# A change to a kernel

A Trainium2 kernel in raw Bass. Each change is traced through the code before it is run; then its result is given, and at the end why.

## The inputs

The reference program's inputs, by name, type and shape:

~~~text
x: float32 [2, 1024, 256]
ctx_768: float32 [2, 77, 192]
L0_attn_W_in: float32 [2064, 256]
L0_attn_b_in: float32 [2064]
L0_attn_in_ln_w: float32 [256]
L0_attn_in_ln_b: float32 [256]
L0_attn_W_out: float32 [256, 512]
L0_attn_out_ln_w: float32 [256]
L0_attn_out_ln_b: float32 [256]
L0_attn_smear_factor: float32 [16]
L0_attn_log_scale: float32 [16]
L0_xattn_Wq: float32 [256, 1024]
L0_xattn_Wk: float32 [192, 1024]
L0_xattn_Wv: float32 [192, 1024]
L0_xattn_Wout: float32 [1024, 256]
L0_xattn_bout: float32 [256]
L0_ffn_gate_w: bfloat16 [32, 256]
L0_ffn_bias: float32 [32]
L0_ffn_W1: bfloat16 [32, 256, 128]
L0_ffn_W3: bfloat16 [32, 256, 128]
L0_ffn_W2: bfloat16 [32, 128, 256]
L0_ffn_sw1: bfloat16 [128, 256]
L0_ffn_sw3: bfloat16 [128, 256]
L0_ffn_sw2: bfloat16 [256, 128]
L1_attn_Wq: float32 [256, 1024]
L1_attn_Wk: float32 [256, 256]
L1_attn_Wv: float32 [256, 256]
L1_attn_Wo: float32 [1024, 256]
L1_xattn_Wq: float32 [256, 256]
L1_xattn_bq: float32 [256]
L1_xattn_Wkv: float32 [512, 192]
L1_xattn_bkv: float32 [512]
L1_xattn_Wo: float32 [256, 256]
L1_xattn_bo: float32 [256]
L1_ffn_Ws1: float32 [256, 128]
L1_ffn_Ws2: float32 [128, 256]
L1_ffn_W1: float32 [8, 256, 128]
L1_ffn_W2: float32 [8, 128, 256]
L1_ffn_Wr: float32 [256, 8]
L2_attn_Wq: float32 [256, 256]
L2_attn_Wk: float32 [256, 256]
L2_attn_Wv: float32 [256, 256]
L2_attn_Wo: float32 [256, 256]
L2_xattn_Wq: float32 [256, 256]
L2_xattn_Wk: float32 [256, 192]
L2_xattn_Wv: float32 [256, 192]
L2_xattn_Wo: float32 [256, 256]
L2_xattn_bo: float32 [256]
L2_ffn_prototypes: float32 [32, 256]
L2_ffn_B: float32 [32, 16, 256]
L2_ffn_A: float32 [32, 256, 16]
L2_ffn_bias: float32 [32, 256]
L2_ffn_temp: float32 []
L3_attn_W_dq: float32 [128, 256]
L3_attn_W_uq: float32 [256, 128]
L3_attn_W_dkv: float32 [128, 256]
L3_attn_W_uk: float32 [256, 128]
L3_attn_W_uv: float32 [256, 128]
L3_attn_W_o: float32 [256, 256]
L3_xattn_g_x: float32 [256]
L3_xattn_b_x: float32 [256]
L3_xattn_g_c: float32 [192]
L3_xattn_b_c: float32 [192]
L3_xattn_Wq: float32 [256, 1024]
L3_xattn_Wk: float32 [192, 1024]
L3_xattn_Wv: float32 [192, 1024]
L3_xattn_Wo: float32 [1024, 256]
L3_ffn_ln_scale: float32 [256]
L3_ffn_ln_bias: float32 [256]
L3_ffn_attn_w: float32 [256, 256]
L3_ffn_attn_b: float32 [256]
L3_ffn_gate_w: float32 [8, 256]
L3_ffn_w1: float32 [8, 256, 1024]
L3_ffn_b1: float32 [8, 1024]
L3_ffn_w2: float32 [8, 1024, 256]
L3_ffn_b2: float32 [8, 256]
L3_ffn_next_w: float32 [256, 256]
L3_ffn_next_b: float32 [256]
~~~

## The kernel

This version passes the check below. Parts that the changes do not touch are left out, as marked.

~~~python
from contextlib import ExitStack, contextmanager
import concourse.bass as bass
from concourse import mybir
F32 = mybir.dt.float32
BF16 = mybir.dt.bfloat16
ALU = mybir.AluOpType
ACT = mybir.ActivationFunctionType
AX = mybir.AxisListType
P = 128
D = 256
DC = D // P
B, T = 2, 1024
N = B * T
NT = N // P
TB = T // P
M = 77
CTX = 192
# ... lines 18 to 33 left out
    def __init__(self, eng, sem, n, turn):
        self.eng, self.sem, self.n, self.turn, self.at = eng, sem, n, turn, 0
# ... lines 36 to 39 left out
    def value(self, at=None):
        return self.turn * self.n + (self.at if at is None else at)
    def wait(self, at=None):
# ... lines 43 to 45 left out
class Phase:
    def __init__(self, k, name):
        self.k, self.name, self.ctx, self.sems, self.s = k, name, ExitStack(), [], {}
    def sb(self, name, shape, dt=F32):
        return self.ctx.enter_context(self.k.nc.sbuf_tensor(f"{self.name}_{name}", shape, dt))
    def sem(self, name):
        s = self.k.nc.alloc_semaphore(f"{self.name}_{name}")
        self.sems.append(s)
        return s
# ... lines 55 to 66 left out
    def __init__(self, ph, x_in, x_out, xt_out, bias=None, pre=None):
        self.ph, self.x_in, self.x_out, self.xt_out, self.bias, self.pre = ph, x_in, x_out, xt_out, bias, pre
        k = ph.k
        self.y = k.ps[:, 2:4, :].rearrange("p b (t d) -> p (b t) d", d=D)
        self.y_of = lambda g: self.y
        self.own_y = True
        self.by_head = None
        self.tp = k.ps[:, 4:6, :]
        self.xin = ph.sb("xin", [P, GT, D])
        self.r = ph.sb("r", [P, GT, D])
        self.stats = ph.sb("stats", [P, GT, 6])
        self.mv = ph.sb("mv", [P, GT, 2])
        self.ve = ph.sb("ve", [P, GT])
        self.gap = ph.sb("gap", [P, 1])
        self.sd = ph.sb("sd", [P, GT])
        self.rs = ph.sb("rs", [P, GT])
        self.xn = ph.sb("xn", [P, GT, D])
        self.xts = ph.sb("xts", [P, DC, GN])
        ph.sems_of("y_ready xin_ld r_done chain ve_ready sd_ready xn_ready xn_turned xts_ready x_st xt_st")
        self.norms = 2 if pre else 1
        self.n_chain = (self.norms - 1) * (3 * GT + 3) + (bias is not None) + 2 * GT + 1
    def load(self, sp, g):
        ph = self.ph
# ... lines 90 to 92 left out
        ph = self.ph
# ... lines 94 to 102 left out
    def _norm(self, dve, ch, g, n, src, dst, done=None):
        ph = self.ph
# ... lines 105 to 125 left out
        ph = self.ph
# ... lines 127 to 153 left out
        ph = self.ph
# ... lines 155 to 162 left out
        ph = self.ph
# ... lines 164 to 253 left out
    def __init__(self, tiles, scores, mask_at, maxima, exps, turns, values, group, first, last):
        self.tiles, self.scores, self.mask_at, self.maxima, self.exps = tiles, scores, mask_at, maxima, exps
        self.turns, self.values, self.group, self.first, self.last = turns, values, group, first, last
# ... lines 257 to 283 left out
def attention(k, name, units, heads, dk, dh, qt, kt, v_all, o_all, kv_of=1, n_keys=N, key_rows=P):
    nc = k.nc
    cross = units[0].mask_at is None
    HB = min(2, heads)
    turns = heads // HB
    U = len(units)
# ... lines 290 to 293 left out
    before = [sum(len(u.turns) for u in units[:i]) for i in range(U + 1)]
    G = before[-1]
    OG = units[-1].group + 1
    per = units[0].per
    with Phase(k, name) as ph:
        nslot = HB if small else 1
        qs = ph.sb("q", [kd, nslot, kc, N])
        ks = ph.sb("k", [kd, nslot, kc, n_keys])
# ... lines 302 to 304 left out
        nmax = ph.sb("nmax", [P, 2, GT])
# ... lines 306 to 310 left out
        S = [k.ps[:, 0:2, :].rearrange("p b c -> p (b c)"), k.ps[:, 2:4, :].rearrange("p b c -> p (b c)")]
        TP = [k.ps[:, 4, :], k.ps[:, 5, :]]
        O = [k.ps[:, 6, :], k.ps[:, 7, :]]
        steps = [(p, u) for p in range(HB) for u in range(U)]
        W = HB * U
        def groups_before(n):
            return (n // U) * G + before[n % U]
        with nc.Block() as block:
# ... lines 319 to 343 left out
            def _(pe):
                pe.sem_inc(ph.s["values"], W)
                with times(pe, turns) as t:
# ... lines 347 to 363 left out
                    def turn(n):
# ... lines 365 to 368 left out
                        for a, group in enumerate(u.turns):
                            pe.wait_ge(ph.s["moved"], t * (HB * G) + g0 + a + 1)
                            for src, rows, dst in group:
                                at = dst % 512
# ... lines 373 to 414 left out
            def _(dve):
                dve.sem_inc(ph.s["moved"], 2)
                dve.sem_inc(ph.s["normed"], 2)
                with times(dve, turns) as t:
                    base = t * W
                    def maximum(n):
# ... lines 421 to 423 left out
                        if cross:
                            w = u.maxima[0][1]
                            src = S[n % 2][:, 0:GT * u.step].rearrange("p (j c) -> p j c", j=GT)[:, :, 0:w]
# ... lines 427 to 430 left out
                    def move(n):
# ... lines 432 to 435 left out
                        for a, group in enumerate(u.turns):
                            dve.wait_ge(ph.s["turned"], t * (HB * G) + g0 + a + 1)
                            rows = group[0][1]
                            lo, w = group[0][2], len(group) * P
                            dve.tensor_copy(pt[0:rows, n % 2, lo:lo + w], TP[(g0 + a) % 2][0:rows, 0:w]).then_inc(ph.s["moved"], 1)
                    def norm(n):
# ... lines 442 to 449 left out
                        dve.wait_ge(ph.s["recips"], t * (HB * OG) + og + 1)
                        tile0 = u.tiles[-1] - per + 1
                        src = O[og % 2][:, 0:per * dh].rearrange("p (t d) -> p t d", d=dh)
                        h = t * HB + p
                        dst = o_all[:, tile0:tile0 + per, ds(h * dh, dh)]
                        dve.tensor_tensor(dst, src, rsum[:, og % 2, :, None].to_broadcast([P, per, dh]), ALU.mult).then_inc(ph.s["normed"], 1)
# ... lines 456 to 458 left out
                            maximum(n + 1)
                        move(n)
                        if n:
                            norm(n - 1)
# ... lines 463 to 475 stand in the diff
    def __init__(self, turn, batch, q0, heads, firsts, merge, units):
        self.turn, self.batch, self.q0, self.heads = turn, batch, q0, heads
        self.firsts, self.merge, self.units = firsts, merge, units
class First:
    def __init__(self, p, tile, n, step, key, w, chunk, masked):
        self.p, self.tile, self.n, self.step, self.key, self.w, self.chunk, self.masked = p, tile, n, step, key, w, chunk, masked
class Second:
# ... lines 483 to 490 stand in the diff
        self.merges = [sum(st.merge for st in steps[:s]) for s in range(len(steps) + 1)]
    def maxima(self, s):
        n = len(self.steps[s].firsts)
        return [("max", s, i) for i in range(n)] + [("turn", s, n)]
    def lay(self, PR, C, ones):
        S = len(self.steps)
        items, beside = [], [[[] for _ in range(PR + 2)] for _ in self.units]
        def add(what):
            items.append(what)
            return len(items) - 1
        before = [add(it) for s in range(self.lead) for it in self.maxima(s)]
# ... lines 502 to 510 stand in the diff
                w = QC - self.units[n][1].off
                after_ = self.units[n + 1][1] if n + 1 < len(self.units) else None
                w1 = QC - after_.off if after_ else 0
                parts += [(n, k, 2 * C * w1) for k in range(PR)] + [(n, PR, 4 * w)] + ([(n, PR + 1, 4 * w)] if ones else [])
            total, done, spent, all_cost = sum(p[2] for p in parts), 0, 0, sum(cost)
            for n, k, c in parts:
# ... lines 517 to 538 stand in the diff
    for t in range(H // G):
        for b in range(B):
            for c in range(T // QC):
                firsts = [First(p, 0, gq, P, 0, M, 0, False) for p in range(G)]
                steps.append(Step(t, b, c * QC, range(t * G, (t + 1) * G), firsts, False, [Second(0, b, 0, False, True, True)]))
    return Plan(steps, M, M, 4, 2, 4)
def packed_attention(k, name, plan, G, stack, q, kk, v_all, o_t, kv_of=1, q_pos=None, k_pos=None, gate=None):
    nc = k.nc
    dh = stack.dh
    MR = P // G
    own_sums = dh < MR
    C = len(stack.rows)
    R = stack.m_row
    GQ = QC // P
    KR = plan.key_rows
    KH = G if kv_of == 1 else 1
    steps, units = plan.steps, plan.units
    S, U = len(steps), len(units)
    PR = G // 2
    GB = T // QC
    LEAD, INV, SPR = plan.lead, plan.invert_at, plan.spread_at
# ... lines 560 to 571 stand in the diff
    def parts_of(s):
        return 2 if pairs and len(steps[s].units) % 2 == 0 and all(u.off == 0 for u in steps[s].units[0:2]) else 1
    y_full = [16 * sum(parts_of(j) for j in range(s % KEEP, s + 1, KEEP)) for s in range(S)]
# ... lines 575 to 582 stand in the diff
        o_raw = ph.sb("o_raw", [P, RAW, QC])
        sums = None if own_sums else ph.sb("sums", [P, 2, QC])
        ones = None if own_sums else ph.sb("ones", [P, SR])
        y_col, r_col = ph.sb("y_col", [P, 2, KEEP, YC]), ph.sb("r_col", [P, KEEP, YC])
        r_row = ph.sb("r_row", [P, KEEP, QC])
        spread = ph.sb("spread", [P, P])
        ph.sems_of("cleared zeroed k_filled q_filled a_done maxed merged split b_done exps values evac recips loading gated c_ld joined")
        ld = [ph.sem(f"ld{i}") for i in range(LOADS)]
# ... lines 591 to 601 stand in the diff
        with nc.Block() as block:
            @block.sync
            def _(sp):
# ... lines 605 to 623 stand in the diff
                        for g in range(GB):
                            rows = q_pos[h0:h0 + G, :, b * T + g * QC:b * T + (g + 1) * QC]
                            sp.dma_start(qs[99:102, slot, 0, g, :, :], rows.rearrange("h r n -> r h n")).then_inc(ld[slot], 16)
                        sp.dma_start(ks[96:99, slot, :, 0, :], k_pos[h0:h0 + G, :, b * T:(b + 1) * T].rearrange("h r n -> r h n")).then_inc(ld[slot], 16)
                def maximum_rows(s):
# ... lines 629 to 634 stand in the diff
                    load(tb)
                for s in range(S):
                    maximum_rows(s)
                    tb = (s - LEAD - 1) // 2 + LOADS
                    if s >= LEAD and s % 2 and tb < TBS:
                        load(tb)
# ... lines 641 to 647 stand in the diff
                    pool.wait_ge(s_["cleared"], 1)
                    pool.memset(ones[:], 1.0).then_inc(s_["cleared"], 1)
                pool.wait_ge(s_["cleared"], n_clear)
                for n in range(S + INV - 1):
                    if n < S:
                        s, st = n, steps[n]
                        pool.wait_ge(s_["evac"], EV * (s + 1))
                        if own_sums:
                            pool.dma_start(y_col[:, 0, s % KEEP, :], o_raw[dh:P:MR, s % RAW, :]).then_inc(y_ld[s % KEEP], 16)
                        for half in range(0 if own_sums else parts_of(s)):
                            pool.dma_start(y_col[:, half, s % KEEP, :], sums[half * G * SR:(half + 1) * G * SR:SR, s % 2, :]).then_inc(y_ld[s % KEEP], 16)
                        if gate is not None:
                            b0 = st.batch * T + st.q0
                            raw = o_raw[:, s % RAW, :]
                            pool.tensor_tensor(raw, raw, gate[:, st.turn, b0:b0 + QC], ALU.mult).then_inc(s_["gated"], 1)
                    s = n - INV + 1
                    if s >= 0:
                        pool.wait_ge(s_["recips"], s + 1)
                        pool.dma_start(r_row[0:G, s % KEEP, :], r_col[:, s % KEEP, :]).then_inc(r_ld[s % KEEP], 16)
            @block.tensor
            def _(pe):
                def item(a):
# ... lines 670 to 683 stand in the diff
                                            ks[0:stack.max_rows, slot, f.p if KH > 1 else 0, 0, f.key:f.key + f.w], start=True, stop=not f.masked)
                        if f.masked:
                            ins = pe.matmul(sa[:, f.w - P:f.w], k.ident_b[:], k.mask[:], start=False, stop=True)
                    elif what == "turn":
                        pe.wait_ge(s_["maxed"], a)
                        if st.merge:
# ... lines 690 to 696 stand in the diff
                def scores(n, pr):
                    s, u = units[n]
# ... lines 699 to 716 stand in the diff
                    w = QC - u.off
                    pe.wait_ge(s_["exps"], PR * (n + 1))
                    if u.first and s >= NX:
                        pe.wait_ge(s_["evac"], EV * (s - NX + 1))
                    for p, h in enumerate(steps[s].heads):
# ... lines 722 to 725 left out
                def totals(n):
# ... lines 727 to 731 left out
                    for m in range(n - halves + 1, n + 1):
                        u, w = units[m][1], QC - units[m][1].off
                        half = (m - n0) % halves
                        for p in range(G):
                            r0 = (half * G + p) * SR
# ... lines 737 to 760 left out
            def _(act):
                def evacuate(s):
                    act.wait_ge(s_["values"], plan.first_unit[s + 1])
                    if s >= RAW:
                        act.wait_ge(s_["maxed"], spread_of[s - RAW])
                    act.activation(o_raw[:, s % RAW, :], X[s % 2], ACT.Copy).then_inc(s_["evac"], 1)
# ... lines 767 to 772 left out
                for n, (s, u) in enumerate(units):
# ... lines 774 to 776 left out
                    for pr in range(PR):
                        x = n * PR + pr
                        act.wait_ge(s_["b_done"], x + 1)
                        act.activation(probs[0:KR, n % SLOTS, 2 * pr:2 * pr + 2, 0:w], SB[x % 2][:, :, 0:w], ACT.Exp).then_inc(s_["exps"], 1)
                    if u.first and s:
                        evacuate(s - 1)
                evacuate(S - 1)
            @block.vector
            def _(dve):
# ... lines 786 to 804 stand in the diff
                    else:
                        b0 = st.batch * T + st.q0
                        dve.wait_ge(s_["gated"] if gate is not None else s_["evac"], s + 1 if gate is not None else EV * s + 1)
                        dve.tensor_tensor(o_t[:, st.turn, b0:b0 + QC], sa, o_raw[:, s % RAW, :], ALU.mult).then_inc(s_["maxed"], 1)
                def invert(s):
                    dve.wait_ge(y_ld[s % KEEP], y_full[s])
                    y = y_col[:, 0, s % KEEP, :]
                    if parts_of(s) == 2:
                        dve.tensor_tensor(y, y, y_col[:, 1, s % KEEP, :], ALU.add).then_inc(s_["joined"], 1)
# ... lines 814 to 820 stand in the diff
                    item(a)
                for n in range(U):
                    for part in beside[n]:
                        for a in part:
# ... lines 825 to 831 left out
def project_columns(k, name, o_t, FC, wo, x_in, x_out, xt_out, bias=None, pre=None):
    nc = k.nc
    with Phase(k, name) as ph:
# ... lines 835 to 839 left out
        n_ld = 16 * (1 + (bias is not None) + 2 * bool(pre))
# ... lines 841 to 881 left out
def turn_out(k, name, o_t, dh, MR, x_in, x_out, xt_out):
    nc = k.nc
    FC = o_t.shape[1]
# ... lines 885 to 920 left out
def project_out(k, name, o_all, F, wo, x_in, x_out, xt_out, bias=None, pre=None, gate=None):
    nc = k.nc
    FC = F // P
# ... lines 924 to 931 left out
        n_ld = 16 * ((wo is not None) + (bias is not None) + 2 * bool(pre))
# ... lines 933 to 1090 left out
def l0_self_attention(k, x_in, x_out, xt_out):
    nc, a = k.nc, k.a
    H, E = 16, 512
    DH = E // H
    EC = E // P
    HPC = P // DH
    norm_columns(k, "l0n", x_in, k.xnt, a["L0_attn_in_ln_w"], a["L0_attn_in_ln_b"])
    qt, kt = halves_of(k, "l0_q", E), halves_of(k, "l0_k", E)
    q_pos, k_pos = k.dram("l0_q_pos", [H, 3, N], F16), k.dram("l0_k_pos", [H, 3, N], F16)
    with ExitStack() as keep:
        v_all = keep.enter_context(nc.sbuf_tensor("l0_v_all", [P, NT, E], F32))
        gate = keep.enter_context(nc.sbuf_tensor("l0_gate", [P, EC, N], F32))
        with Phase(k, "l0p") as ph:
# ... lines 1104 to 1111 left out
            st = ph.sb("st", [P, 2, T])
# ... lines 1113 to 1128 left out
            with nc.Block() as block:
# ... lines 1130 to 1224 left out
                def _(dve):
# ... lines 1226 to 1233 left out
                    with dve.Fori(0, B) as b:
                        done = b * DONE
                        dve.wait_ge(ph.s["sig_ready"], b + 1)
                        dve.tensor_tensor_scan(pos[:], ones[:], sig[:], 0.0, ALU.mult, ALU.add).then_inc(ph.s["pos_ready"], 1)
                        dve.wait_ge(ph.s["pos_ready"], b + 1)
                        dve.wait_ge(ph.s["pos_st"], 32 * b)
                        parts = Count(dve, ph.s["pos_parts"], 6, b)
                        left = pos[:]
                        for i in range(3):
                            parts.step(dve.tensor_copy(pp[:, i, :], left))
                            if i < 2:
                                parts.wait()
                                parts.step(dve.tensor_tensor(rest[:, i, :], left, pp[:, i, :], ALU.subtract))
                                left = rest[:, i, :]
                            parts.wait()
# ... lines 1249 to 1255 left out
                        for c in range(EC):
# ... lines 1257 to 1261 left out
                            dve.scalar_tensor_tensor(out=st[:, c % 2, 1:T], in0=kraw[:, 0:T - 1], scalar=sg[:, 0, c:c + 1],
                                                     in1=st[:, c % 2, 1:T], op0=ALU.mult, op1=ALU.add).then_inc(ph.s["k_ready"], 1)
                            dve.wait_ge(ph.s["k_hi"], b * EC + c + 1)
                            dve.tensor_tensor(los[:, c % 2, :], st[:, c % 2, :], his[:, c % 2, :], ALU.subtract).then_inc(ph.s["lo_done"], 1)
                        for j in range(TB):
# ... lines 1267 to 1273 stand in the diff
        self.head = head
        self.parts, self.kind, self.scale, self.bias, self.dsts, self.n_dst, self.dst, self.needs = \
            parts, kind, scale, bias, dsts, n_dst, dst, needs
def column_parts(w, xs, c):
    return [(h * 512, 512, [(w[:, d, c * P:(c + 1) * P], xs[:, d, h * 512:(h + 1) * 512]) for d in range(w.shape[1])])
# ... lines 1279 to 1282 left out
def project_in(k, ph, xt, xs, jobs, loads, rope=None, split=False):
    nc = k.nc
    NJ = len(jobs)
    assert NJ % 2 == 0
    st = ph.sb("st", [P, 2, T])
    tmp = ph.sb("tmp", [P, 4, T]) if rope else None
    freed = [ph.sem("freed0"), ph.sem("freed1")]
    stored = [ph.sem("stored0"), ph.sem("stored1")]
    his, los = (ph.sb("his", [P, 2, T], F16), ph.sb("los", [P, 2, T], F16)) if split else (None, None)
    ph.sems_of("storing hi_done lo_done w_ld x_ld jobs_done staged kept rows_done mults rotated rstored")
    slot = [k.ps[:, 0:2, :].rearrange("p b c -> p (b c)"), k.ps[:, 2:4, :].rearrange("p b c -> p (b c)")]
    stores = [j for j in range(NJ) if jobs[j].kind == "store"]
    keeps = [j for j in range(NJ) if jobs[j].kind == "keep"]
    firsts = [j for j in range(NJ) if jobs[j].kind == "first"]
    rows = [j for j in range(NJ) if jobs[j].kind == "rows"]
    R = len(firsts)
    out_of = [[sum(jobs[i].n_dst for i in range(j) if i % 2 == s and jobs[i].kind == "store") for j in range(NJ + 1)] for s in range(2)]
    with nc.Block() as block:
# ... lines 1301 to 1342 left out
        def _(act):
            act.wait_ge(ph.s["w_ld"], 16 * len(loads))
            with act.Fori(0, B) as b:
                for j, job in enumerate(jobs):
# ... lines 1347 to 1365 left out
                    else:
                        F = job.parts[0][1]
                        src = slot[j % 2].rearrange("p (t f) -> p t f", f=F)
                        if job.head:
                            src = slot[j % 2].rearrange("p (t h r) -> p t h r", h=F // job.head, r=job.head)
# ... lines 1371 to 1417 left out
def l1_self_attention(k, x_in, x_out, xt_out):
    nc, a = k.nc, k.a
    H, KV, DH = 16, 4, 64
    HF = DH // 2
    FQ, FK = H * DH, KV * DH
    qt, kt = halves_of(k, "l1_q", FQ), halves_of(k, "l1_k", FK)
    with ExitStack() as keep:
        v_all = keep.enter_context(nc.sbuf_tensor("l1_v_all", [P, NT, FK], F32))
        with Phase(k, "l1p") as ph:
# ... lines 1427 to 1439 left out
            for j in range(0, TB, 4):
                jobs.append(Job(row_parts(w, xs, FQ + FK, FK, j), "rows", dst=lambda b, j=j: v_all[:, ds(b * TB + j, 4), :]))
            project_in(k, ph, k.xt, xs, jobs,
                       [(w[:, :, 0:FQ], weight_rows(a["L1_attn_Wq"])), (w[:, :, FQ:FQ + FK], weight_rows(a["L1_attn_Wk"])),
# ... lines 1444 to 1450 stand in the diff
    qt, kt = k.dram("l2_qt", [1, D, N]), k.dram("l2_kt", [1, D, N])
    with ExitStack() as keep:
        v_all = keep.enter_context(nc.sbuf_tensor("l2_v_all", [P, NT, D], F32))
        o_all = keep.enter_context(nc.sbuf_tensor("l2_o_all", [P, NT, D], F32))
# ... lines 1455 to 1463 left out
def l3_self_attention(k, x_in, x_out, xt_out):
    nc, a = k.nc, k.a
    H, DH = 16, 16
    qt, kt = halves_of(k, "l3_q", D), halves_of(k, "l3_k", D)
    with ExitStack() as keep:
        MR = 2 * DH
        v_all = keep.enter_context(nc.sbuf_tensor("l3_v_all", [P, NT, H * MR], F32))
        o_t = keep.enter_context(nc.sbuf_tensor("l3_o_t", [P, H * MR // P, N], F32))
# ... lines 1472 to 1474 left out
        with Phase(k, "l3e") as ph:
# ... lines 1476 to 1480 left out
            with nc.Block() as block:
# ... lines 1482 to 1502 left out
                def _(act):
                    for n, (dst, src) in enumerate(((inner[:], k.ps[:, 0, 0:P]), (v_eff[:, 0, :], k.ps[:, 1, 0:D]), (k_eff[:, 0, :], k.ps[:, 2, 0:D]))):
                        act.wait_ge(ph.s["prod"], n + 1)
                        act.activation(dst, src, ACT.Copy).then_inc(ph.s["copied"], 1)
                    act.wait_ge(ph.s["copied"], 3)
        with Phase(k, "l3p") as ph:
# ... lines 1509 to 1512 left out
            low, latent = lat[:, 0:1, :], lat[:, 1:2, :]
            jobs = [Job(column_parts(w, xs, c), "keep", dst=lat[:, c, :]) for c in range(2)]
            jobs += [Job(column_parts(uq, low, c), "store", scale=DH ** -0.5, dsts=to_halves(qt, c), n_dst=2, needs=2) for c in range(2)]
            jobs += [Job(column_parts(k_eff, latent, c), "store", dsts=to_halves(kt, c), n_dst=2, needs=2) for c in range(2)]
# ... lines 1517 to 1523 stand in the diff
    FC = F // P
    CR = CTX - P
    NM = B * M
    W = min(F, 512)
    with Phase(k, name) as ph:
# ... lines 1529 to 1533 left out
        st = ph.sb("st", [P, FC, NM])
# ... lines 1535 to 1539 left out
        else:
            rows = ph.sb("rows", [M, B, CTX])
# ... lines 1542 to 1652 left out
def cross_attention(k, name, H, DH, x_in, x_out, xt_out, xq, wq, wk, wv, wo, scale, bq=None, bk=None, bv=None, bo=None,
                    norm=None, shared_keys=False):
    nc = k.nc
    F = H * DH
    FC = F // P
    stack = None if shared_keys else {16: STACK_16, 64: STACK_64}[DH]
    if stack:
        qt = halves_of(k, f"{name}_q", F)
        kt = {part: k.dram(f"{name}_k_{part}", [F, B * M], F16) for part in "hl"}
    else:
        qt, kt = k.dram(f"{name}_qt", [H, DH, N]), k.dram(f"{name}_kt", [H, DH, B * M])
    with ExitStack() as keep:
        G = 4 if DH <= 32 else 2
        FV = H * P // G if stack else F
        v_all = keep.enter_context(nc.sbuf_tensor(f"{name}_v_all", [P, B, FV], F32))
        if stack:
            o_t = keep.enter_context(nc.sbuf_tensor(f"{name}_o_t", [P, FV // P, N], F32))
        else:
            o_all = keep.enter_context(nc.sbuf_tensor(f"{name}_o_all", [P, NT, F], F32))
# ... lines 1672 to 1697 left out
def l0_cross_attention(k, x_in, x_out, xt_out):
    a = k.a
    H, DH = 8, 128
# ... lines 1701 to 1745 left out
        before = ph.sb("before", [P, P])
        ones = ph.sb("ones", [P, P])
        sc, sel, mask = ph.sb("sc", [P, NT, E]), ph.sb("sel", [P, NT, E]), ph.sb("mask", [P, NT, E])
# ... lines 1749 to 1755 left out
        place = k.ps[:, 1, :].rearrange("p (t e) -> p t e", e=E)
# ... lines 1757 to 1897 left out
        LEAD = 2
# ... lines 1899 to 1998 left out
                    def add(i):
                        s, g = i // NG, i % NG
                        dve.wait_ge(ph.s["y_done"], NG * e + i + 1 + 2 * NG)
                        dve.wait_ge(ph.s["added"], NG * e + max(i + 2 - 1, 0))
                        for j in range(GT):
                            t = g * GT + j
                            ins = dve.scalar_tensor_tensor(out=acc[:, t, :], in0=Y[i % 2][:, j, :], scalar=gates[:, t, ds(e + s, 1)],
                                                           in1=acc[:, t, :], op0=ALU.mult, op1=ALU.add)
                        ins.then_inc(ph.s["added"], 1)
# ... lines 2008 to 2042 left out
        mask = ph.sb("mask", [P, NT, E])
# ... lines 2044 to 2131 left out
    E, R = 32, 16
# ... lines 2133 to 2318 left out
class Kernel:
    def __init__(self, nc, a):
        self.nc, self.a = nc, a
        self.ps = nc.alloc_psum_tensor("ps", [P, 8, 512], F32)
        self.ident = nc.alloc_sbuf_tensor("ident", [P, P], F32)
        self.ident_b = nc.alloc_sbuf_tensor("ident_b", [P, P], BF16)
        self.mask = nc.alloc_sbuf_tensor("mask", [P, P], BF16)
        self.mask_t = nc.alloc_sbuf_tensor("mask_t", [P, P], BF16)
        self.x = [self.dram("x0", [N, D]), self.dram("x1", [N, D])]
        self.xt = self.dram("xt", [D, N])
        self.xnt = self.dram("xnt", [D, N])
# ... lines 2330 to 2365 left out
    def rows(v, n=P):
# ... lines 2367 to 2463 left out
~~~

## The check

Each version is built for the chip and then run in the instruction-level simulator with its race detector on. The run must end, and the outputs must be finite and agree with the reference within bounds. A version can fail by a data race, a semaphore race, a deadlock, NaN or inf, wrong values, a read of memory that it has not written, or a refusal by the build. The simulator fills memory that was never written with NaN and refuses most reads of bytes that still belong to an earlier tile.

## Change 1, to the kernel above

~~~diff
--- before.py
+++ after.py
@@ -463,13 +463,17 @@
                     norm(W - 1)
 F16 = mybir.dt.float16
 class Stack:
-    def __init__(self, dh, q_parts, k_parts, rows, max_rows, m0, m_row, m_chunk, q_fill=1.0):
+    def __init__(self, dh, q_parts, k_parts, rows, max_rows, m0, m_row, m_chunk, q_fill=1.0, halved=False, paired=False):
         self.dh, self.q_parts, self.k_parts, self.rows, self.max_rows = dh, q_parts, k_parts, rows, max_rows
         self.m0, self.m_row, self.m_chunk, self.q_fill = m0, m_row, m_chunk, q_fill
+        self.halved, self.paired = halved, paired
 STACK_32 = Stack(32, [(0, 0, "h"), (0, 32, "h"), (0, 64, "l")], [(0, 0, "h"), (0, 32, "l"), (0, 64, "h")], [104], 102, 96, 102, 0)
+TILED_32 = Stack(32, STACK_32.q_parts, STACK_32.k_parts, [104], 38, 96, 102, 0, paired=True)
+TILED_16 = Stack(16, [(0, 0, "h"), (0, 16, "h"), (0, 32, "l")], [(0, 0, "h"), (0, 16, "l"), (0, 32, "h")], [64], 48, 32, 48, 0, q_fill=0.0, halved=True, paired=True)
 STACK_16 = Stack(16, [(0, 0, "h"), (0, 16, "h"), (0, 32, "l"), (0, 48, "l")], [(0, 0, "h"), (0, 16, "l"), (0, 32, "h"), (0, 48, "l")],
                  [128], 126, 64, 126, 0, q_fill=0.0)
 STACK_64 = Stack(64, [(0, 0, "h"), (0, 64, "h"), (1, 0, "l")], [(0, 0, "h"), (0, 64, "l"), (1, 0, "h")], [128, 128], 128, 64, 126, 1, q_fill=0.0)
+TILED_64 = Stack(64, STACK_64.q_parts, STACK_64.k_parts, [128, 128], 64, 64, 126, 1, q_fill=0.0, paired=True)
 QC = 512
 HALF = P // 2
 class Step:
@@ -483,8 +487,8 @@
     def __init__(self, key, vb, off, masked, first, last):
         self.key, self.vb, self.off, self.masked, self.first, self.last = key, vb, off, masked, first, last
 class Plan:
-    def __init__(self, steps, key_rows, n_keys, lead, invert_at, spread_at):
-        self.steps, self.key_rows, self.n_keys = steps, key_rows, n_keys
+    def __init__(self, steps, key_rows, n_keys, lead, invert_at, spread_at, paired=False):
+        self.steps, self.key_rows, self.n_keys, self.paired = steps, key_rows, n_keys, paired
         self.lead, self.invert_at, self.spread_at = lead, invert_at, spread_at
         self.units = [(s, u) for s, st in enumerate(steps) for u in st.units]
         self.first_unit = [sum(len(st.units) for st in steps[:s]) for s in range(len(steps) + 1)]
@@ -502,9 +506,15 @@
         for s, st in enumerate(self.steps):
             todo = self.maxima(s + self.lead) if s + self.lead < S else []
             cost = [0.15 + st.firsts[0].w / 900 if it[0] == "max" else 0.7 for it in todo]
+            if self.paired:
+                n_max = len(todo) // 2 * 2
+                todo = [todo[i:i + 2] for i in range(0, n_max, 2)] + [[it] for it in todo[n_max:]]
+                cost = [0.3 + st.firsts[0].w / 450] * (n_max // 2) + [0.7] * (len(todo) - n_max // 2)
+            else:
+                todo = [[it] for it in todo]
             if s >= self.spread_at:
                 at = len(todo) * 2 // 5
-                todo.insert(at, ("spread", s - self.spread_at, 0))
+                todo.insert(at, [("spread", s - self.spread_at, 0)])
                 cost.insert(at, 0.8)
             parts = []
             for n in range(self.first_unit[s], self.first_unit[s + 1]):
@@ -517,22 +527,23 @@
                 done += c
                 while todo and (spent + cost[0] / 2) * total <= done * all_cost:
                     spent += cost.pop(0)
-                    beside[n][k].append(add(todo.pop(0)))
-            for it in todo:
-                beside[parts[-1][0]][parts[-1][1]].append(add(it))
+                    beside[n][k] += [add(it) for it in todo.pop(0)]
+            for group in todo:
+                beside[parts[-1][0]][parts[-1][1]] += [add(it) for it in group]
         rest = [add(("spread", s, 0)) for s in range(S - self.spread_at, S)]
         return items, before, beside, rest
-def causal_plan(H, G):
+def causal_plan(H, G, paired=False):
     gq = QC // P
     steps = []
     for t in range(H // G):
         for b in range(B):
             for c in range(T // QC):
+                order = [(p + e, i) for p in range(0, G, 2) for i in range(gq) for e in range(2)] if paired else [(p, i) for p in range(G) for i in range(gq)]
                 firsts = [First(p, i, 1, w, d * QC, w, d, d == c)
-                          for d in range(c + 1) for p in range(G) for i in range(gq) for w in [QC if d < c else (i + 1) * P]]
+                          for d in range(c + 1) for p, i in order for w in [QC if d < c else (i + 1) * P]]
                 units = [Second(j * P, b * TB + j, max(0, j * P - c * QC), j >= c * gq, j == 0, j == (c + 1) * gq - 1) for j in range((c + 1) * gq)]
                 steps.append(Step(t, b, c * QC, range(t * G, (t + 1) * G), firsts, c > 0, units))
-    return Plan(steps, P, T, 2, 1, 2)
+    return Plan(steps, P, T, 2, 1, 2, paired)
 def context_plan(H, G):
     gq = QC // P
     steps = []
@@ -560,12 +571,17 @@
     pairs = not own_sums and G == 2
     SR = P // 4
     SLOTS = 4 if pairs else 3
-    LOADS = LEAD // 2 + 2
+    LOADS = 2 if stack.paired and not stack.halved else LEAD // 2 + 2
     KEEP = SPR + 1
     RAW = SPR + 2
     TBS = S // 2
     YC = G * QC // P
-    n_ld = len(stack.q_parts) * GB + len(stack.k_parts) + (GB + 1 if q_pos is not None else 0)
+    paired, halved = stack.paired, stack.halved
+    apart = paired and not halved
+    HB = 2 if halved else 1
+    n_ld = HB * (len(stack.q_parts) * GB + len(stack.k_parts)) + (GB + 1 if q_pos is not None else 0)
+    n_first = 2 * (GB + 1) * (2 if q_pos is not None else 1)
+    NSA = 3 if paired and own_sums else 2
     items, before, beside, rest = plan.lay(PR, C, not own_sums)
     turned_at = {s: a + 1 for a, (what, s, i) in enumerate(items) if what == "turn"}
     spread_of = {s: a + 1 for a, (what, s, i) in enumerate(items) if what == "spread"}
@@ -575,8 +591,11 @@
     join = [sum(parts_of(j) == 2 for j in range(s)) for s in range(S + 1)]
     invert_after = [[s for s in range(S) if s + INV < S and plan.first_unit[s + INV + 1] - 1 == n] for n in range(U)]
     with Phase(k, name) as ph:
-        qs = ph.sb("qs", [P, LOADS, C, GB, G, QC], F16)
-        ks = ph.sb("ks", [P, LOADS, KH, C, plan.n_keys], F16)
+        qs = ph.sb("qs", [P, LOADS, C, GB, G // HB, QC], F16)
+        ks = ph.sb("ks", [P, LOADS, KH // HB, C, plan.n_keys], F16)
+        KA = max(KH // 2, 1)
+        qa = ph.sb("qa", [P, LOADS, GB, G // 2, QC], F16) if apart else None
+        ka = ph.sb("ka", [P, LOADS, KA, plan.n_keys], F16) if apart else None
         probs = ph.sb("probs", [P, SLOTS, G, QC])
         nmax = ph.sb("nmax", [P, LEAD, 2, G, GQ])
         mh, ml = ph.sb("mh", [G * GQ, LEAD, P], F16), ph.sb("ml", [G * GQ, LEAD, P], F16)
@@ -591,11 +610,16 @@
         m_ld = [ph.sem(f"m_ld{i}") for i in range(LEAD)]
         y_ld = [ph.sem(f"y_ld{i}") for i in range(KEEP)]
         r_ld = [ph.sem(f"r_ld{i}") for i in range(KEEP)]
-        SA = [k.ps[:, i, :] for i in range(2)]
-        SB = [k.ps[0:KR, 2 + 2 * i:4 + 2 * i, :] for i in range(2)]
-        X = [k.ps[:, 6, :], k.ps[:, 7, :] if own_sums else k.ps[:, 6, :]]
+        SA = [k.ps[:, i, :] for i in range(NSA)]
+        SB = [k.ps[0:KR, NSA + 2 * i:NSA + 2 + 2 * i, :] for i in range(2)]
+        NX = 2 if own_sums and NSA == 2 else 1
+        X = [k.ps[:, 8 - NX if own_sums else 6, :], k.ps[:, 7, :] if own_sums else k.ps[:, 6, :]]
         Y = k.ps[:, 7, :]
-        NX = 2 if own_sums else 1
+        a_ld = [ph.sem(f"a_ld{i}") for i in range(LOADS)] if apart else ld
+        def place(p):
+            return ((p % 2) * HALF, p // 2) if halved else (0, p)
+        def row_of_max(p):
+            return (p % 2) * (G // 2) + p // 2 if halved else p
         s_ = ph.s
         EV = 1 if own_sums else 2
         n_clear = 1 if own_sums else 2
@@ -605,19 +629,46 @@
                 def load(tb):
                     st = steps[2 * tb]
                     slot = tb % LOADS
+                    h0, b = st.heads[0], st.batch
+                    hk = h0 // kv_of
+                    if apart and tb >= LOADS:
+                        sp.wait_ge(s_["a_done"], turned_at[2 * (tb - LOADS) + 1])
+                    if q_pos is not None and tb < LOADS:
+                        sp.wait_ge(s_["k_filled"], slot + 1)
+                        sp.wait_ge(s_["q_filled"], slot + 1)
+                    for e in range(2 if apart else 0):
+                        rows = q["h"][h0 * dh:(h0 + G) * dh].rearrange("(h d) n -> d h n", d=dh)[:, e::2, :]
+                        k_rows = kk["h"][hk * dh:(hk + KH) * dh].rearrange("(h d) n -> d h n", d=dh)
+                        k_rows = k_rows[:, e::2, :] if KH > 1 else k_rows
+                        e0 = e * HALF
+                        for g in range(GB):
+                            sp.dma_start(qa[e0:e0 + dh, slot, g, :, :], rows[:, :, b * T + g * QC:b * T + (g + 1) * QC]).then_inc(a_ld[slot], 16)
+                        sp.dma_start(ka[e0:e0 + dh, slot, :, :], k_rows[:, :, b * plan.n_keys:(b + 1) * plan.n_keys]).then_inc(a_ld[slot], 16)
+                        if q_pos is not None:
+                            for g in range(GB):
+                                rows = q_pos[h0 + e:h0 + G:2, :, b * T + g * QC:b * T + (g + 1) * QC]
+                                sp.dma_start(qa[e0 + dh + 3:e0 + dh + 6, slot, g, :, :], rows.rearrange("h r n -> r h n")).then_inc(a_ld[slot], 16)
+                            sp.dma_start(ka[e0 + dh:e0 + dh + 3, slot, :, :], k_pos[h0 + e:h0 + G:2, :, b * T:(b + 1) * T].rearrange("h r n -> r h n")).then_inc(a_ld[slot], 16)
                     if tb >= LOADS:
                         sp.wait_ge(s_["b_done"], PR * plan.first_unit[2 * (tb - LOADS) + 2])
                     else:
                         sp.wait_ge(s_["k_filled"], slot + 1)
                         sp.wait_ge(s_["q_filled"], slot + 1)
-                    h0, b = st.heads[0], st.batch
                     sp.sem_inc(s_["loading"], 1)
-                    hk = h0 // kv_of
-                    for c, r0, part in stack.q_parts:
+                    for e in range(2 if halved else 0):
+                        e0 = e * HALF
+                        for c, r0, part in stack.q_parts:
+                            rows = q[part][h0 * dh:(h0 + G) * dh].rearrange("(h d) n -> d h n", d=dh)[:, e::2, :]
+                            for g in range(GB):
+                                sp.dma_start(qs[e0 + r0:e0 + r0 + dh, slot, c, g, :, :], rows[:, :, b * T + g * QC:b * T + (g + 1) * QC]).then_inc(ld[slot], 16)
+                        for c, r0, part in stack.k_parts:
+                            rows = kk[part][hk * dh:(hk + KH) * dh].rearrange("(h d) n -> d h n", d=dh)[:, e::2, :]
+                            sp.dma_start(ks[e0 + r0:e0 + r0 + dh, slot, :, c, :], rows[:, :, b * plan.n_keys:(b + 1) * plan.n_keys]).then_inc(ld[slot], 16)
+                    for c, r0, part in stack.q_parts if not halved else []:
                         rows = q[part][h0 * dh:(h0 + G) * dh].rearrange("(h d) n -> d h n", d=dh)
                         for g in range(GB):
                             sp.dma_start(qs[r0:r0 + dh, slot, c, g, :, :], rows[:, :, b * T + g * QC:b * T + (g + 1) * QC]).then_inc(ld[slot], 16)
-                    for c, r0, part in stack.k_parts:
+                    for c, r0, part in stack.k_parts if not halved else []:
                         rows = kk[part][hk * dh:(hk + KH) * dh].rearrange("(h d) n -> d h n", d=dh)
                         sp.dma_start(ks[r0:r0 + dh, slot, :, c, :], rows[:, :, b * plan.n_keys:(b + 1) * plan.n_keys]).then_inc(ld[slot], 16)
                     if q_pos is not None:
@@ -629,6 +680,12 @@
                     st = steps[s]
                     sp.wait_ge(s_["maxed"], turned_at[s])
                     for i, m in enumerate((mh, ml)):
+                        for e in range(2 if halved else 0):
+                            half = G * GQ // 2
+                            sp.dma_start(qs[e * HALF + R + i:e * HALF + R + i + 1, (s // 2) % LOADS, 0, st.q0 // QC, :, :],
+                                         m[e * half:(e + 1) * half, s % LEAD, :]).then_inc(m_ld[s % LEAD], 16)
+                        if halved:
+                            continue
                         sp.dma_start(qs[R + i:R + i + 1, (s // 2) % LOADS, stack.m_chunk, st.q0 // QC, :, :], m[:, s % LEAD, :]).then_inc(m_ld[s % LEAD], 16)
                 sp.dma_start(spread[:], k.a["c_spread"][0 if G == 4 else 1]).then_inc(s_["c_ld"], 16)
                 for tb in range(min(LOADS, TBS)):
@@ -641,7 +698,11 @@
             @block.gpsimd
             def _(pool):
                 for i in range(LOADS):
-                    pool.memset(ks[stack.m0:R + 2, i, :, stack.m_chunk, :], 1.0).then_inc(s_["k_filled"], 1)
+                    if halved:
+                        pool.memset(ks[stack.m0:HALF, i], 1.0)
+                    for e0 in (0, HALF) if q_pos is not None else ():
+                        pool.memset(ka[e0 + dh:e0 + dh + 6, i], 1.0)
+                    pool.memset(ks[P - HALF + stack.m0:P, i] if halved else ks[stack.m0:R + 2, i, :, stack.m_chunk, :], 1.0).then_inc(s_["k_filled"], 1)
                 pool.wait_ge(s_["k_filled"], LOADS)
                 pool.memset(r_row[:], 0.0).then_inc(s_["cleared"], 1)
                 if not own_sums:
@@ -670,14 +731,25 @@
                     what, s, i = items[a]
                     st = steps[s]
                     slot = (s // 2) % LOADS
-                    sa = SA[a % 2]
+                    sa = SA[a % NSA]
                     if what == "max":
                         if i == 0 and s % 2 == 0:
-                            pe.wait_ge(ld[slot], 16 * n_ld * (s // 2 // LOADS + 1))
-                        if a >= 2:
-                            pe.wait_ge(s_["maxed"], a - 1)
+                            pe.wait_ge(a_ld[slot], 16 * (n_first if apart else n_ld) * (s // 2 // LOADS + 1))
+                        if a >= NSA:
+                            pe.wait_ge(s_["maxed"], a - NSA + 1)
                         f = st.firsts[i]
-                        for j in range(f.n):
+                        if paired:
+                            e0, g = (f.p % 2) * HALF, f.p // 2
+                            rows = slice(e0, e0 + stack.max_rows)
+                            left = qa[rows, slot, st.q0 // QC, g, f.tile * P:(f.tile + 1) * P] if apart else qs[rows, slot, 0, st.q0 // QC, g, f.tile * P:(f.tile + 1) * P]
+                            kg = g if KH > 1 else 0
+                            right = ka[rows, slot, kg, f.key:f.key + f.w] if apart else ks[rows, slot, kg, 0, f.key:f.key + f.w]
+                            ins = pe.matmul(sa[:, 0:f.w], left, right, start=True, stop=not f.masked)
+                            if f.masked and i % 2 == 0:
+                                return
+                            if f.masked:
+                                pe.matmul(SA[(a - 1) % NSA][:, f.w - P:f.w], k.ident_b[:], k.mask[:], start=False, stop=True).then_inc(s_["a_done"], 1)
+                        for j in range(0 if paired else f.n):
                             col = j * f.step
                             q0 = (f.tile + j) * P
                             ins = pe.matmul(sa[:, col:col + f.w], qs[0:stack.max_rows, slot, 0, st.q0 // QC, f.p, q0:q0 + P],
@@ -690,7 +762,7 @@
                             pe.wait_ge(s_["merged"], plan.merges[s + 1])
                         ins = pe.transpose(sa[0:G * GQ, 0:P], nmax[:, s % LEAD, 0, :, :].rearrange("p g t -> p (g t)"), k.ident[:])
                     else:
-                        pe.wait_ge(s_["maxed"], a - 1)
+                        pe.wait_ge(s_["maxed"], a - NSA + 1)
                         pe.wait_ge(r_ld[s % KEEP], 16 * (s // KEEP + 1))
                         ins = pe.matmul(sa, spread[:], r_row[:, s % KEEP, :], start=True, stop=True)
                     ins.then_inc(s_["a_done"], 1)
@@ -699,18 +771,23 @@
                     st = steps[s]
                     slot = (s // 2) % LOADS
                     if u.first and pr == 0:
-                        pe.wait_ge(m_ld[s % LEAD], 32 * (s // LEAD + 1))
+                        pe.wait_ge(m_ld[s % LEAD], 32 * HB * (s // LEAD + 1))
+                        if apart and s % 2 == 0:
+                            pe.wait_ge(ld[slot], 16 * n_ld * (s // 2 // LOADS + 1))
                     w = QC - u.off
                     x = n * PR + pr
                     if x >= 2:
                         pe.wait_ge(s_["exps"], x - 1)
                     for half in range(2):
                         p = 2 * pr + half
+                        e0, g = place(p)
                         for d, r in enumerate(stack.rows):
-                            ins = pe.matmul(SB[x % 2][:, half, 0:w], ks[0:r, slot, p if KH > 1 else 0, d, u.key:u.key + KR],
-                                            qs[0:r, slot, d, st.q0 // QC, p, u.off:QC], start=d == 0, stop=d == C - 1 and not u.masked)
-                        if u.masked:
+                            ins = pe.matmul(SB[x % 2][:, half, 0:w], ks[e0:e0 + r, slot, g if KH > 1 else 0, d, u.key:u.key + KR],
+                                            qs[e0:e0 + r, slot, d, st.q0 // QC, g, u.off:QC], start=d == 0, stop=d == C - 1 and not u.masked)
+                        if u.masked and not halved:
                             ins = pe.matmul(SB[x % 2][:, half, 0:P], k.ident_b[:], k.mask_t[:], start=False, stop=True)
+                    for half in range(2 if u.masked and halved else 0):
+                        ins = pe.matmul(SB[x % 2][:, half, 0:P], k.ident_b[:], k.mask_t[:], start=False, stop=True)
                     ins.then_inc(s_["b_done"], 1)
                 def values(n):
                     s, u = units[n]
@@ -786,19 +863,19 @@
                 def item(a):
                     what, s, i = items[a]
                     st = steps[s]
-                    sa = SA[a % 2]
+                    sa = SA[a % NSA]
                     dve.wait_ge(s_["a_done"], a + 1)
                     if what == "max":
                         f = st.firsts[i]
                         src = sa[:, 0:f.w] if f.n == 1 else sa[:, 0:f.n * f.step].rearrange("p (t m) -> p t m", m=f.step)[:, :, 0:f.w]
-                        dve.tensor_reduce(nmax[:, s % LEAD, f.chunk, f.p, f.tile:f.tile + f.n], src, AX.X, ALU.max, negate=True).then_inc(s_["maxed"], 1)
+                        dve.tensor_reduce(nmax[:, s % LEAD, f.chunk, row_of_max(f.p), f.tile:f.tile + f.n], src, AX.X, ALU.max, negate=True).then_inc(s_["maxed"], 1)
                         if st.merge and i == len(st.firsts) - 1:
                             dve.wait_ge(s_["maxed"], a + 1)
                             both = [nmax[:, s % LEAD, c, :, :] for c in range(2)]
                             dve.tensor_tensor(both[0], both[0], both[1], ALU.min).then_inc(s_["merged"], 1)
                     elif what == "turn":
                         if s >= LEAD:
-                            dve.wait_ge(m_ld[s % LEAD], 32 * (s // LEAD))
+                            dve.wait_ge(m_ld[s % LEAD], 32 * HB * (s // LEAD))
                         dve.tensor_copy(mh[:, s % LEAD, :], sa[0:G * GQ, 0:P]).then_inc(s_["split"], 1)
                         dve.wait_ge(s_["split"], s + 1)
                         dve.tensor_tensor(ml[:, s % LEAD, :], sa[0:G * GQ, 0:P], mh[:, s % LEAD, :], ALU.subtract).then_inc(s_["maxed"], 1)
@@ -814,7 +891,11 @@
                         dve.wait_ge(s_["joined"], join[s + 1])
                     dve.reciprocal(r_col[:, s % KEEP, :], y).then_inc(s_["recips"], 1)
                 for i in range(LOADS):
-                    dve.memset(qs[stack.m0:R + 2, i, stack.m_chunk, :, :, :], stack.q_fill).then_inc(s_["q_filled"], 1)
+                    if halved:
+                        dve.memset(qs[stack.m0:HALF, i], stack.q_fill)
+                    for e0 in (0, HALF) if q_pos is not None else ():
+                        dve.memset(qa[e0 + dh:e0 + dh + 6, i], 1.0)
+                    dve.memset(qs[P - HALF + stack.m0:P, i] if halved else qs[stack.m0:R + 2, i, stack.m_chunk, :, :, :], stack.q_fill).then_inc(s_["q_filled"], 1)
                 if KR < P:
                     dve.memset(probs[HALF:P], 0.0).then_inc(s_["zeroed"], 1)
                 for a in before:
@@ -1267,7 +1348,7 @@
                             dve.wait_ge(ph.s["pe_done"], done + CH + EC + 2 + j)
                             dve.tensor_tensor(v_all[:, ds(b * TB + j, 1), :], PV[j % 2][:, None, :], brow[:, None, :], ALU.add).then_inc(ph.s["v_ready"], 1)
         with nc.sbuf_tensor("l0_o_t", [P, EC, N], F32) as o_t:
-            packed_attention(k, "l0a", causal_plan(H, 4), 4, STACK_32, qt, kt, v_all, o_t, q_pos=q_pos, k_pos=k_pos, gate=gate)
+            packed_attention(k, "l0a", causal_plan(H, 4, True), 4, TILED_32, qt, kt, v_all, o_t, q_pos=q_pos, k_pos=k_pos, gate=gate)
             project_columns(k, "l0o", o_t, EC, a["L0_attn_W_out"], x_in, x_out, xt_out, pre=(a["L0_attn_out_ln_w"], a["L0_attn_out_ln_b"]))
 class Job:
     def __init__(self, parts, kind, scale=1.0, bias=None, dsts=None, n_dst=0, dst=None, needs=0, head=None):
@@ -1444,7 +1525,7 @@
                         (w[:, :, FQ + FK:], weight_rows(a["L1_attn_Wv"])), (cos[:], a["c_cos"]), (sin[:], a["c_sin"])], (cos, sin),
                        split=True)
         with nc.sbuf_tensor("l1_o_t", [P, FQ // P, N], F32) as o_t:
-            packed_attention(k, "l1a", causal_plan(H, 2), 2, STACK_64, qt, kt, v_all, o_t, kv_of=H // KV)
+            packed_attention(k, "l1a", causal_plan(H, 2, True), 2, TILED_64, qt, kt, v_all, o_t, kv_of=H // KV)
             project_columns(k, "l1o", o_t, FQ // P, a["L1_attn_Wo"], x_in, x_out, xt_out)
 def l2_self_attention(k, x_in, x_out, xt_out):
     nc, a = k.nc, k.a
@@ -1517,7 +1598,7 @@
             jobs += [Job(row_parts(v_eff, latent, 0, D, j), "rows", dst=lambda b, j=j: by_head[:, ds(b * TB + j, 4), :, 0:DH], needs=2, head=DH) for j in range(0, TB, 4)]
             project_in(k, ph, k.xt, xs, jobs, [(w[:, :, 0:P], weight_rows(a["L3_attn_W_dq_T"])), (w[:, :, P:], weight_rows(a["L3_attn_W_dkv"])),
                                                (uq[:, 0, :], a["L3_attn_W_uq_T"])], split=True)
-        packed_attention(k, "l3a", causal_plan(H, 4), 4, STACK_16, qt, kt, v_all, o_t)
+        packed_attention(k, "l3a", causal_plan(H, 4, True), 4, TILED_16, qt, kt, v_all, o_t)
         turn_out(k, "l3o", o_t, DH, MR, x_in, x_out, xt_out)
 def context(k, name, kt, v_all, F, wk, wv, bk=None, bv=None, norm=None, pad=None):
     nc, a = k.nc, k.a
~~~

### Trace

1. The hunks in order.
 - Stacks: `TILED_32` (max_rows 38), `TILED_16` (rows [64], max_rows 48, m_row 48, halved), `TILED_64` (max_rows 64), with flags `halved` and `paired`.
 - `Plan.paired`; `lay` groups maxima in twos; `causal_plan` interleaves heads p and p+1.
 - `LOADS` 2 where apart; new `n_first`, `NSA`; `n_ld` scaled by `HB`.
 - `qs`/`ks` reshaped; new `qa`/`ka`; PSUM lists `SA`, `SB`, `X`; semaphores `a_ld`.
 - SP `load` and `maximum_rows`; Pool and DVE fills.
 - PE `item` and `scores`; DVE `item`; three callers (l0, l1, l3).

2. Stacks. In l0, `qa` rows e0..e0+31 hold q hi, rows 32..34 ones and rows 35..37 `q_pos`. `ka` holds k hi, `k_pos` at 32..34 and ones at 35..37. Thirty-eight rows give score plus position from hi parts only. This is used just for the maximum, and the same m enters every exponent of a row, so its rounding cancels. In l3, rows 0..47 hold hh, hl, lh; only the tiny l·l term is lost. Rows 48 and 49 carry m against ones in `ks`, and rows 50..63 of `qs` are zero.

3. Does grouping keep pairs adjacent and aligned with `i % 2`? Maxima per step number (c+1)·G·gq: 16 or 32 for G=4, 8 or 16 for G=2. With the turn the list is odd, so `n_max` covers exactly the maxima and the turn stands alone. Cost has `n_max // 2` plus 1 entries, matching `todo`. The spread goes in as its own group, so never inside a pair. In `order`, e is innermost, so even i is the even head, and both members share tile, key and w.

4. Counts of `a_done`. An even masked item returns with no increment. The odd one issues its matmul, then the mask on `SA[(a - 1) % NSA]` with one increment, then its own mask with another. Could the odd item wait on its unmarked partner? With NSA=2 it waits for `maxed >= a - 1`, meaning items up to a-2; item a-1 is not needed. At a=1 there is no wait; at a=3 it wants 2, given by items 0 and 1. With NSA=3 it wants a-2, weaker still. DVE wants `a+1`, so the counts stay one per item, in order. No deadlock here.

5. PSUM. l3 has own_sums (16 < 32): NSA=3, SA banks 0..2, SB 3..4 and 5..6, NX=1, both X entries bank 7. l0 and l1 keep NSA=2, SB 2..5, X 6, Y 7. Unpaired context keeps NX=2 and banks 6, 7. Sharing bank 7 in l3: `values` waits `EV * (s - NX + 1)` = s when s ≥ 1, so all earlier evacuations are complete. ACT runs `evacuate(s - 1)` after the exps of step s's first unit, which come before that wait is needed, so it is reachable.

6. Row tiles. The Trainium skill's PSUM page says different row tiles must not write one bank at once. The pair writes partitions 0.. and 64.. into different SA banks. In l3 `scores`, e0 = (p%2)·64 goes with half = p%2, so again two banks. Each mask is a 128-row matmul following in program order, so it is not of one tiling mode with the 64-row matmuls of the pair. Reuse of a bank waits on `maxed` or `exps`.

7. Load counts. l0 apart: per e, 2 q + 1 k + 2 q_pos + 1 k_pos = 6, twice 12; `n_first` = 2·3·2 = 12. l1: 2·3 = 6, as issued. l3: 2·(3·2+3) = 18 = `n_ld`. Each slot has its own semaphore, and a reload on `a_ld` follows `a_done`, one on `ld` follows `b_done`, each past PE's wait on the full count, so increments of two loads do not mix.

8. Two slots instead of three: does anything stall or get overwritten? SP loads tb 0, 1; after `maximum_rows(3)`, (3-2-1)//2+2 = 2, so load(2). It waits `a_done >= turned_at[1]`, issues `qa`/`ka`, then waits `b_done` through step 1. Maxima of step 4 lie beside step 2, and their `a_ld` DMAs are already released. `maximum_rows(3)` needs turn 3, beside step 1. At s=5 load(3) waits on turn 3 and steps 2, 3. The last in l1 is s=29, tb=15 of 16. `maximum_rows(4)` overwrites slot 0's m row only after load(2)'s `b_done` wait. `scores` newly waits `ld` on even steps. No cycle and no early overwrite.

9. Shapes of `maximum_rows` in l3: 8 rows of 128 into [1, 2, 512], 1024 elements each. `row_of_max` puts heads 0, 2, 1, 3 in order, so half e holds heads e and e+2, matching g = p//2. Four DMAs give 64 = 32·HB. DVE's reuse wait uses 32·HB too.

10. Fills. Pool issues `pool.memset(ks[stack.m0:HALF, i], 1.0)` or the `ka` fills without an increment; only the last memset counts. Does `k_filled` cover them? The GPSIMD page says each core takes its instructions in strict FIFO and an instruction completes after all eight cores signal, so the later completion implies the earlier one. No Pool instruction reads the bytes another core wrote here. DVE fills likewise precede the `q_filled` increment on a strict FIFO engine. Starts 32 and 96 with at most 32 partitions fit quadrants. In l0 the `qa`/`ka` DMAs wait on both fills; in l1 nothing is filled there and DMAs write all 128 rows. In l3 the load waits on both before overwriting rows 32..47.

11. Never-written reads: l0 rows 0..37 and 64..101 are written; l3 rows 0..63 and 64..127 are covered by loads, fills and m. The DVE fill `qs[32:64, i]` has four free dims, one of size 1; the SBUF page's 4-D layout admits that.

12. Space. l0: `qs`+`ks` go from 49152 to 32768 bytes, `qa`+`ka` add 16384, net zero. l1 falls by 4096 and l3 by 24576.

13. No fault was met. The riskiest new access is the held-back increment of the even masked maximum, closed by the odd item's increment on `SA[(a - 1) % NSA]`; next are the uncounted Pool fills, closed by per-core order. The forecast is a pass.

Verdict before the run: it passes the check (chance of passing: 82 in 100).

### Result

The version passed the check. It also gave the right result on a Trainium2 chip.

## Why change 1 passed

A near version produced NaN or inf:

~~~text
NonfiniteError: dt.float32@ps_set+2048:[[4096, 128], [512, 2], [1, 384]]_acted has 4283 nonfinite elements, 4.356892903645834%
~~~

From that version to this one:

~~~diff
--- before.py
+++ after.py
@@ -469,5 +469,5 @@
         self.halved, self.paired = halved, paired
 STACK_32 = Stack(32, [(0, 0, "h"), (0, 32, "h"), (0, 64, "l")], [(0, 0, "h"), (0, 32, "l"), (0, 64, "h")], [104], 102, 96, 102, 0)
-TILED_32 = Stack(32, STACK_32.q_parts, STACK_32.k_parts, [104], 35, 96, 102, 0, paired=True)
+TILED_32 = Stack(32, STACK_32.q_parts, STACK_32.k_parts, [104], 38, 96, 102, 0, paired=True)
 TILED_16 = Stack(16, [(0, 0, "h"), (0, 16, "h"), (0, 32, "l")], [(0, 0, "h"), (0, 16, "l"), (0, 32, "h")], [64], 48, 32, 48, 0, q_fill=0.0, halved=True, paired=True)
 STACK_16 = Stack(16, [(0, 0, "h"), (0, 16, "h"), (0, 32, "l"), (0, 48, "l")], [(0, 0, "h"), (0, 16, "l"), (0, 32, "h"), (0, 48, "l")],
@@ -634,4 +634,7 @@
                     if apart and tb >= LOADS:
                         sp.wait_ge(s_["a_done"], turned_at[2 * (tb - LOADS) + 1])
+                    if q_pos is not None and tb < LOADS:
+                        sp.wait_ge(s_["k_filled"], slot + 1)
+                        sp.wait_ge(s_["q_filled"], slot + 1)
                     for e in range(2 if apart else 0):
                         rows = q["h"][h0 * dh:(h0 + G) * dh].rearrange("(h d) n -> d h n", d=dh)[:, e::2, :]
@@ -645,5 +648,5 @@
                             for g in range(GB):
                                 rows = q_pos[h0 + e:h0 + G:2, :, b * T + g * QC:b * T + (g + 1) * QC]
-                                sp.dma_start(qa[e0 + dh:e0 + dh + 3, slot, g, :, :], rows.rearrange("h r n -> r h n")).then_inc(a_ld[slot], 16)
+                                sp.dma_start(qa[e0 + dh + 3:e0 + dh + 6, slot, g, :, :], rows.rearrange("h r n -> r h n")).then_inc(a_ld[slot], 16)
                             sp.dma_start(ka[e0 + dh:e0 + dh + 3, slot, :, :], k_pos[h0 + e:h0 + G:2, :, b * T:(b + 1) * T].rearrange("h r n -> r h n")).then_inc(a_ld[slot], 16)
                     if tb >= LOADS:
@@ -698,4 +701,6 @@
                     if halved:
                         pool.memset(ks[stack.m0:HALF, i], 1.0)
+                    for e0 in (0, HALF) if q_pos is not None else ():
+                        pool.memset(ka[e0 + dh:e0 + dh + 6, i], 1.0)
                     pool.memset(ks[P - HALF + stack.m0:P, i] if halved else ks[stack.m0:R + 2, i, :, stack.m_chunk, :], 1.0).then_inc(s_["k_filled"], 1)
                 pool.wait_ge(s_["k_filled"], LOADS)
@@ -889,4 +894,6 @@
                     if halved:
                         dve.memset(qs[stack.m0:HALF, i], stack.q_fill)
+                    for e0 in (0, HALF) if q_pos is not None else ():
+                        dve.memset(qa[e0 + dh:e0 + dh + 6, i], 1.0)
                     dve.memset(qs[P - HALF + stack.m0:P, i] if halved else qs[stack.m0:R + 2, i, stack.m_chunk, :, :, :], stack.q_fill).then_inc(s_["q_filled"], 1)
                 if KR < P:
~~~

The likeliest place to break is the position term of l0's maximum. The score adds k_pos and q_pos, and each needs a row of ones opposite it. In the passing version `qa` takes `q_pos` at `e0 + dh + 3:e0 + dh + 6`, `ka` takes `k_pos` at `e0 + dh:e0 + dh + 3`, and the memsets of `e0 + dh:e0 + dh + 6` supply the ones at rows 32..34 of `qa` and 35..37 of `ka`; `max_rows` 38 contracts both groups.

The near version put `q_pos` and `k_pos` on the same rows 32..34 with 35 rows and no ones. That contracts q_pos times k_pos instead of their sum, so the maximum subtracted before the exponential is not the row's maximum. The real scores still use the full `qs`/`ks` stack, so an exponent can grow past fp32. The message fits: the nonfinite values are in a `_acted` result read from PSUM at offset 2048 with pattern `[512, 2], [1, 384]`, the two-bank shape of `SB[x % 2][:, :, 0:w]` under `ACT.Exp` at w = 384. Overflow is the likely form; the message says only nonfinite.

The added `k_filled` and `q_filled` waits keep the DMAs behind those memsets.

The trace in hindsight. The forecast was right. Step 2 decided it: it pairs rows 32..34 and 35..37 with ones and counts 38, exactly what the near version lacks; step 10 adds the fill waits. False: step 2, "hi parts only": the position rows carry all three parts, 3 + 3 rows. Step 6, "writes partitions 0.. and 64..": the pair reads its operand rows there, and each `sa[:, 0:f.w]` output covers all 128 partitions; the two banks are right. Step 5, "Unpaired context keeps NX=2", is too broad: it holds with `own_sums` (DH 16), while at DH 64 `NX` is 1 with X in bank 6 and Y in bank 7, as before. Step 10 cites the GPSIMD page for strict FIFO, which the TensorE and PSUM pages state. Step 9, "8 rows of 128 into [1, 2, 512]" recounts to 1024 and holds. Step 12 recounts: l0 `qs`/`ks` 3 to 2 slots frees 16384 bytes, `qa`/`ka` add 16384. Step 10's claim that an uncounted memset is covered by the next one's completion rests on in-order cores and engine; the pass agrees. Step 5 used `evacuate` lines that are printed and its `values` wait likewise.

To carry over. When a maximum is computed from a shortened operand stack, match every added row of one operand to its partner row in the other, and check that constant rows are filled before the DMAs overwrite part of them.
